# A change to a kernel

A Trainium2 kernel in raw Bass. Each change is traced through the code before it is run; then its result is given, and at the end why.

## The inputs

From the reference program:

~~~python
kernel_name = 'mk_cond_seq_d4_seqx_r8_6e42ae'
~~~

The reference program's inputs, by name, type and shape:

~~~text
x: float32 [32, 32, 256]
itok_B_1_2: int32 [32]
itok_B_17_1546: int32 [32]
_lenS: int32 [32]
L0_cond_W_down: float32 [3, 256, 128]
L0_cond_b_down: float32 [3, 128]
L0_cond_W_up: float32 [3, 128, 256]
L0_cond_b_up: float32 [3, 256]
L0_cond_gamma: float32 [3, 256]
L0_cond_beta: float32 [3, 256]
L1_cond_Wq: float32 [256, 256]
L1_cond_Wk: float32 [256, 256]
L1_cond_Wv: float32 [256, 256]
L1_cond_Wp: float32 [256, 256]
L1_cond_bp: float32 [256]
L1_cond_cW1: float32 [256, 1024]
L1_cond_cb1: float32 [1024]
L1_cond_cW2: float32 [1024, 256]
L1_cond_cb2: float32 [256]
L1_cond_mW1: float32 [512, 1024]
L1_cond_mb1: float32 [1024]
L1_cond_mW2: float32 [1024, 256]
L1_cond_mb2: float32 [256]
L2_cond_W_down: float32 [3, 256, 128]
L2_cond_b_down: float32 [3, 128]
L2_cond_W_up: float32 [3, 128, 256]
L2_cond_b_up: float32 [3, 256]
L2_cond_gamma: float32 [3, 256]
L2_cond_beta: float32 [3, 256]
L3_cond_W_down: float32 [3, 256, 128]
L3_cond_b_down: float32 [3, 128]
L3_cond_W_up: float32 [3, 128, 256]
L3_cond_b_up: float32 [3, 256]
L3_cond_ln_w: float32 [3, 256]
L3_cond_ln_b: float32 [3, 256]
~~~

## The kernel

This version passes the check below. Parts that the changes do not touch are left out, as marked.

~~~python
from contextlib import ExitStack
import concourse.bass as bass
from concourse import mybir
F32 = mybir.dt.float32
F32R = mybir.dt.float32r
I32 = mybir.dt.int32
U32 = mybir.dt.uint32
ALU = mybir.AluOpType
ACT = mybir.ActivationFunctionType
X_AXIS = mybir.AxisListType.X
P = 128
B, S, D = 32, 32, 256
N = B * S
R = 3
KD = D // P
HID = 4 * D
JT = HID // P
HALF = N // 2
G = HALF // P
WB = P // S
WIN = N // P
MESSY = (4, 5)
FULL = WIN - len(MESSY)
PASSES = FULL + 2 * len(MESSY)
ORDER = {0: (0, 1, 2, 3, 6, 7, 4, 5), 2: tuple(range(WIN)), 3: tuple(range(WIN))}
HALF_FULL = 4
LN_EPS = 1e-5
SCALE = float(D) ** -0.5
BD, GAMMA0, BETA0, GAMMA2, BETA2 = (0, 1, 2), 3, 5, 7, 9
PER_ROLE = 11
BP = PER_ROLE * R
CB1, CB2 = BP + KD, BP + KD + JT
MB1, MB2 = CB2 + KD, CB2 + KD + JT
ROWS = MB2 + KD
XSLOTS, YSLOTS, WSLOTS, TSLOTS = 3, 4, 4, 8
LOAD_BANKS = (2, 2, 1, 2, 1, 2, 1, 2)
PROJECT_BANKS, SCORE_BANKS = (0, 4), (2, 7)
PHASES = ((0, HALF), (HALF, HALF), (0, HALF), (HALF, HALF // 2), (HALF + HALF // 2, HALF // 2))
STAGE = 3
def full_column(c):
    return c if c < MESSY[0] else c - len(MESSY)
def row_column(c):
    return FULL + c - MESSY[0] if c in MESSY else full_column(c)
def role_columns(c):
    if c in MESSY:
        return [FULL + 2 * (c - MESSY[0]) + n for n in range(2)]
    return [full_column(c)]
def place_of(layer, c):
    return ORDER[layer].index(c)
def like_done(layer, c):
    return 1 + sum((d in MESSY) == (c in MESSY) for d in ORDER[layer][:place_of(layer, c)])
def passes_of(layer):
    return [(c, column) for c in ORDER[layer] for column in role_columns(c)]
def pass_of(layer, c):
    return [n for n, (d, _) in enumerate(passes_of(layer)) if d == c]
def plan():
    steps = [("order",), ("chunk_vecs",), ("fold_transpose", 0), ("fold_transpose", 1), ("vectors",), ("fold", 0, 0), ("load", 0, 0),
             ("fold", 0, 1), ("fold_low", 0)]
    first = (("up0", 1), ("center0", 2), ("down0", 0), ("load0", -1), ("turn0", 3))
    last_a = (("down2", 0), ("down3", 2), ("center2", 1), ("finish3", 4))
    last_b = (("load2", -1), ("up2", 0), ("turn2", 1), ("up3", 2))
    def tick0(t):
        for name, late in first:
            if 0 <= t - late < WIN:
                steps.append((name[:-1], 0, ORDER[0][t - late]))
    for t in range(7):
        tick0(t)
        if t == 0:
            steps.append(("rest",))
        if t == 2:
            steps.append(("seq_vecs",))
        if t in (2, 4):
            steps.append(("fold", 1, t // 4))
        if t == 5:
            steps.append(("fold_low", 1))
    steps.extend([("split", 0)])
    tick0(7)
    steps.extend([("project", 0)])
    tick0(8)
    steps.extend([("scores", 0)])
    tick0(9)
    steps.extend([("probs", 0), ("values", 0)])
    tick0(10)
    steps.extend([("split", 1), ("mix", 0), ("project", 1), ("weights", 0), ("values", 1), ("weights", 1),
                  ("scores", 1), ("probs", 1), ("weights", 2), ("weights", 3)])
    steps.extend([("hidden", 0, j) for j in range(4)])
    steps.extend([("codes",), ("mix", 1)])
    steps.extend([("hidden", 0, j) for j in range(4, 8)])
    steps.extend([("weights", 4), ("outer", 0, 0), ("weights", 5)])
    for j in range(JT):
        steps.append(("hidden", 1, j))
        if j in (1, 4):
            steps.append(("weights", 6 + (j == 4)))
    steps.extend([("outer", 1, 0), ("weights", 8)])
    for j in range(JT):
        steps.append(("hidden", 2, j))
        if j == 3:
            steps.append(("weights", 9))
    steps.extend([("outer", 2, 0)])
    starts = {0: 0, 1: 1, 2: 2, 3: 3, 4: 6, 5: 7, 6: 11, 7: 12}
    def half_tick(n):
        for name, late in (last_a, last_b)[n % 2]:
            for c, start in starts.items():
                if start == n // 2 - late:
                    steps.append((name[:-1], int(name[-1]), c))
    n = -1
    for phase in (3, 4):
        for unit in [("hidden", phase, j) for j in range(JT)] + [("outer", phase, q) for q in range(4)]:
            steps.append(unit)
            if unit != ("hidden", 3, 0):
                half_tick(n)
                n += 1
    while n < 2 * (starts[WIN - 1] + 5):
        half_tick(n)
        n += 1
    return steps
def build(nc, a, out):
    steps = plan()
    with ExitStack() as ctx:
        at = [(nc.sbuf_base + 31) // 32 * 32]
        def place(name, shape, dt, offset=None):
            size = 4
            for n in shape[1:]:
                size *= n
            size = (size + 31) // 32 * 32
            if offset is None:
                offset = at[0]
                at[0] += size
            return nc.alloc_sbuf_tensor_at(name, shape, dt, offset=offset)
        def sem(name):
            return ctx.enter_context(nc.semaphore(name))
        bank = [ctx.enter_context(nc.psum_tensor(f"bank{b}", [P, 512], F32)) for b in range(8)]
        scratch = at[0]
        roles_i = place("roles_i", [P, B], I32)
        roles = place("roles", [P, B], F32)
        lower = place("lower", [B, B], F32)
        same = place("same", [B, B], F32)
        is_role = place("is_role", [P, R, B], F32)
        more = place("more", [P, R + 1, 8], F32)
        seat = place("seat", [B, P], F32)
        seat2 = place("seat2", [B, P], F32)
        spread = place("spread", [B, 2, P], F32)
        sorts = place("sorts", [B, B], F32)
        at[0] = max(at[0], scratch + 4 * KD * HALF)
        ident = place("ident", [P, P], F32)
        count_row = place("count_row", [P, B], F32)
        four_row = place("four_row", [P, 8], F32)
        tok_col = place("tok_col", [P, 1], F32)
        part_col = place("part_col", [P, 1], F32)
        gelu_first = place("gelu_first", [P, 1], F32)
        part_col2 = place("part_col2", [P, 1], F32)
        row_col = place("row_col", [P, 1], F32)
        seq_col = place("seq_col", [P, 1], F32)
        seq_from = place("seq_from", [P, WB - 1], F32)
        past = place("past", [P, WB - 1], F32)
        power = place("power", [P, 1], F32)
        role_col_i = place("role_col_i", [B, 2], I32)
        role_col = place("role_col", [B, 1], F32)
        role_of = place("role_of", [B, R], F32)
        counts = place("counts", [P, R + 1], F32)
        fours = place("fours", [P, R + 1], F32)
        bounds = place("bounds", [P, R + 1], F32)
        in_four = place("in_four", [B, 1], F32)
        picks = place("picks", [B, 2, R], F32)
        range_of = place("range_of", [B, 2], F32)
        window_of = place("window_of", [B, FULL], F32)
        is_full = place("is_full", [B, 1], F32)
        rows_of = place("rows_of", [B, FULL], F32)
        over = place("over", [P, FULL], F32)
        chunk_role = place("chunk_role", [P, PASSES], F32)
        chunk_role_i = place("chunk_role_i", [P, PASSES], I32)
        taken = place("taken", [B, R], F32)
        left = place("left", [B, R], F32)
        big = place("big", [B, R], F32)
        left_big = place("left_big", [B, R], F32)
# ... lines 176 to 186 left out
        rest_values = place("rest_values", [B, 4], F32)
        from_row_i = place("from_row_i", [P, WIN], U32)
        rest_role = place("rest_role", [P, 2 * WB], F32)
        token_role_i = place("token_role_i", [P, 2], U32)
# ... lines 191 to 232 left out
        hot_rest = place("hot_rest", [P, 2 * WB], F32)
        hot = place("hot", [P, WIN, P], F32R)
        x1T = place("x1T", [P, KD, N], F32)
        cw1_at = at[0]
# ... lines 237 to 307 left out
        rest_ready = sem("rest_ready")
        role_hot_ready = sem("role_hot_ready")
        chunk_vecs_ps = sem("chunk_vecs_ps")
        seq_hot_ready = sem("seq_hot_ready")
        seq_vecs_ps = sem("seq_vecs_ps")
        seq_vecs_ready = sem("seq_vecs_ready")
        code_sorts_ready = sem("code_sorts_ready")
        codes_ps = sem("codes_ps")
        codes_ready = sem("codes_ready")
        normB_ready = sem("normB_ready")
        dots_copied = sem("dots_copied")
        xT_ps = sem("xT_ps")
        xA_ready = sem("xA_ready")
        downA_ps = sem("downA_ps")
        hA_ready = sem("hA_ready")
        hB_ready = sem("hB_ready")
        hA_raw = sem("hA_raw")
        hB_raw = sem("hB_raw")
        hA_kept = sem("hA_kept")
        hB_kept = sem("hB_kept")
        bu_late_ready = sem("bu_late_ready")
        upA_ps = sem("upA_ps")
        varA_ready = sem("varA_ready")
        rstdA_ready = sem("rstdA_ready")
        normA_ready = sem("normA_ready")
        normA_T_ps = sem("normA_T_ps")
        x1_window = sem("x1_window")
        x1_rest = sem("x1_rest")
        zB_ready = sem("zB_ready")
        zB_rest = sem("zB_rest")
        downB_ps = sem("downB_ps")
        upB_ps = sem("upB_ps")
        varB_ready = sem("varB_ready")
        rstdB_ready = sem("rstdB_ready")
        out_ready = sem("out_ready")
        values_ps = sem("values_ps")
        values_ready = sem("values_ready")
        x1_split = sem("x1_split")
        project_ps = sem("project_ps")
        y_ready = sem("y_ready")
        scores_ps = sem("scores_ps")
        dots_ready = sem("dots_ready")
        exp_ready = sem("exp_ready")
        probs_ready = sem("probs_ready")
        mix_ps = sem("mix_ps")
        ao_high = sem("ao_high")
        ao_ready = sem("ao_ready")
        hidden_ps = sem("hidden_ps")
        g_high = sem("g_high")
        g_ready = sem("g_ready")
        outer_ps = sem("outer_ps")
        cms_full_ready = sem("cms_full_ready")
        cms_high = sem("cms_high")
        cms_ready = sem("cms_ready")
        sum_ready = sem("sum_ready")
        x2_ready = sem("x2_ready")
        def lane_a(layer, c):
            return place_of(layer, c) + (WIN if layer else 0)
        def pass_a(layer, c):
            return [n + (PASSES if layer else 0) for n in pass_of(layer, c)]
        def like_a(layer, c):
            return like_done(layer, c) + ((len(MESSY) if c in MESSY else FULL) if layer else 0)
        def chain_bank(layer, c):
            if layer == 0:
                return 4 + place_of(0, c) % 3
            if layer == 2:
                return 4 + c % 2
            return 6 + c % 2 if c < 6 else 2 + c % 2
        def turn_bank(layer, c):
            return 7 if layer == 0 else chain_bank(2, c)
        def ring_bank(phase, j):
            return 2 + j % (3 if phase < 3 else 2)
        def x1_done(c):
            return (x1_rest, like_done(0, c)) if c in MESSY else (x1_window, KD * like_done(0, c))
        def zB_done(c):
            return (zB_rest, like_done(2, c)) if c in MESSY else (zB_ready, like_done(2, c))
        def first_final(c):
            return 1 + sum((c + 1) * P > tok for tok, _ in PHASES[3:])
        def half_of(phase):
            lo, width = PHASES[phase]
            return lo // HALF, slice(lo % HALF, lo % HALF + width)
        def rows(w, t):
            return a[w][t * P:(t + 1) * P, :]
        def four_tiles(w, t):
            return a[w][t * 4 * P:(t + 1) * 4 * P, :].rearrange("(k p) n -> p k n", p=P)
        def wide(slot):
            return stage[slot][:, :]
        def tiled(slot):
            return stage[slot][:, :].rearrange("p (k n) -> p k n", n=D)
        pieces = []
        for t in range(KD):
            pieces.append((rows("L1_cond_cW1", t), wide, [w[:, t, :] for w in cw1]))
        for t in range(2):
            pieces.append((four_tiles("L1_cond_cW2", t), tiled, [w[:, 4 * t:4 * t + 4, :] for w in cw2]))
        for t in range(2 * KD):
            pieces.append((rows("L1_cond_mW1", t), wide, [w[:, t, :] for w in mw1]))
        for t in range(2):
            pieces.append((four_tiles("L1_cond_mW2", t), tiled, [w[:, 4 * t:4 * t + 4, :] for w in mw2]))
        def filling(p):
            return (p + 2) % STAGE, (p + 2) // STAGE + 1
        down_w = {0: "L0_cond_W_down", 2: "L2_cond_W_down", 3: "L3_cond_W_down"}
        up_w = {0: "L0_cond_W_up", 2: "L2_cond_W_up", 3: "L3_cond_W_up"}
        block = ctx.enter_context(nc.Block())
        @block.sync
        def _(sp):
            sp.dma_start(roles_i[:, :], a["itok_B_1_2"].partition_broadcast(P)).then_inc(ids_in, 16)
            sp.dma_start(role_col_i[:, 0:1], a["itok_B_1_2"].rearrange("(b o) -> b o", o=1)).then_inc(ids_in, 16)
            sp.dma_start(role_col_i[:, 1:2], a["itok_B_17_1546"].rearrange("(b o) -> b o", o=1)).then_inc(ids_in, 16)
            for n, pair in enumerate((("L1_cond_Wq", "L1_cond_Wk"), ("L1_cond_Wv", "L1_cond_Wp"))):
                for m, w in enumerate(pair):
                    sp.dma_start(tiled(n)[:, KD * m:KD * (m + 1), :],
                                 a[w].rearrange("(k p) n -> p k n", p=P)).then_inc(stage_in[n], 16)
            def piece(p):
                slot, _ = filling(p)
                src, view, _ = pieces[p]
                if p == 1:
                    sp.wait_ge(wT_ps, 2)
                elif p == 2:
                    sp.wait_ge(fold_ps, KD)
                elif p > 2:
                    sp.wait_ge(w_ready, p - STAGE + 1)
                sp.dma_start(view(slot), src).then_inc(stage_in[slot], 16)
            role = {}
            def load_role(column):
                role[column] = sp.value_load(chunk_role_i[0:1, column:column + 1], min_val=0, max_val=R - 1)
            def adapter_weights(layer, n):
                c, column = passes_of(layer)[n]
                if layer == 3:
                    slot, down, up, done = n % WSLOTS, wdB, wuB, wB_in
                    if n >= WSLOTS:
                        sp.wait_ge(upB_ps, place_of(3, passes_of(3)[n - WSLOTS][0]) + 1)
                else:
                    i = n + (PASSES if layer else 0)
                    slot, down, up, done = i % WSLOTS, wdA, wuA, wA_in
                    if i >= WSLOTS:
                        user, m = (0, i - WSLOTS) if i - WSLOTS < PASSES else (2, i - WSLOTS - PASSES)
                        sp.wait_ge(upA_ps, lane_a(user, passes_of(user)[m][0]) + 1)
                r = role[column]
                sp.dma_start(down[slot][:, :, :],
                             a[down_w[layer]].rearrange("r (k p) n -> r p k n", p=P)[bass.ds(r, 1), :, :, :]
                             .rearrange("r p k n -> (r p) k n")).then_inc(done[slot], 16)
                sp.dma_start(up[slot][:, :],
                             a[up_w[layer]][bass.ds(r, 1), :, :].rearrange("r p n -> (r p) n")).then_inc(done[slot], 16)
            sp.wait_ge(constants, 2)
            for m, w in enumerate(("L0_cond_b_up", "L2_cond_b_up", "L3_cond_b_up")):
                sp.dma_start(bu_rows[0:2 * R, m, :],
                             a[w].unsqueeze(0).to_broadcast([2, R, D])).then_inc(bu_late_in if m else bu_in, 16)
            piece(0)
            sp.wait_ge(chunks_ready, 1)
            for n in range(PASSES):
                if n == FULL:
                    sp.wait_ge(rest_roles_ready, 1)
                load_role(passes_of(0)[n][1])
                adapter_weights(0, n)
                if n == 7:
                    piece(1)
            for name, w in (("gamma3", "L3_cond_ln_w"), ("beta3", "L3_cond_ln_b")):
                sp.dma_start(table[name][:, :, :], a[w].partition_broadcast(P)).then_inc(tables_in, 16)
            piece(2)
            piece(3)
            for n in range(WSLOTS):
                adapter_weights(2, n)
                adapter_weights(3, n)
            for p in range(4, len(pieces)):
                piece(p)
            for n in range(WSLOTS, PASSES):
                adapter_weights(2, n)
                adapter_weights(3, n)
        @block.tensor
        def _(pe):
            read = [None] * 8
            def take(b, done, value):
                if read[b]:
                    pe.wait_ge(*read[b])
                read[b] = (done, value)
            def split_matmul(dst, w, x, first, last):
                pe.matmul(dst, w[0], x[0], start=first, stop=False)
                pe.matmul(dst, w[0], x[1], start=False, stop=False)
                return pe.matmul(dst, w[1], x[0], start=False, stop=last)
            def vectors():
                pe.wait_ge(constants, 2)
                pe.wait_ge(vectors_in, (3 + 4 * KD) * 16)
                pe.wait_ge(mlp_vectors_in, 5 * 16)
                take(0, vectors_ready, 1)
                pe.transpose(bank[0][:, 0:ROWS], vec_rows[:, :], ident[0:ROWS, 0:ROWS]).then_inc(vectors_ps, 1)
            def find_order():
                pe.wait_ge(sorts_ready, 1)
                take(1, rows_in_ready, 1)
                pe.matmul(bank[1][:, 0:FULL], seat[:, :], rows_of[:, :], start=True, stop=True).then_inc(order_ps, 1)
            def rest():
                pe.wait_ge(rest_sorts_ready, 1)
                pe.wait_ge(spread_ready, 1)
                take(0, rest_ready, 1)
                pe.matmul(bank[0][:, 0:4], seat2[:, :], rest_values[:, :], start=True, stop=True)
                pe.matmul(bank[0][:, 8:8 + 2 * WB], spread[:, 0, :], sorts[:, 16:24],
                          start=True, stop=True).then_inc(rest_ps, 1)
            def chunk_vectors():
                pe.wait_ge(role_hot_ready, 1)
                pe.wait_ge(vectors_in, (3 + 4 * KD) * 16)
                take(5, chunk_vecs_ready, 1)
                pe.matmul(bank[5][:, 0:PER_ROLE * FULL], vec_rows[0:PER_ROLE * R, :],
                          role_pick[:, :, :].rearrange("p v c -> p (v c)"), start=True, stop=True).then_inc(chunk_vecs_ps, 1)
            def seq_vectors():
                pe.wait_ge(seq_hot_ready, 1)
                take(0, seq_vecs_ready, 1)
                pe.matmul(bank[0][:, 0:PER_ROLE * 2 * WB], vec_rows[0:PER_ROLE * R, :],
                          seq_pick[:, :, :].rearrange("p v c -> p (v c)"), start=True, stop=True).then_inc(seq_vecs_ps, 1)
            def codes_sorted():
                pe.wait_ge(code_sorts_ready, 1)
                take(6, codes_ready, 1)
                pe.matmul(bank[6][:, 0:B], spread[:, 1, :], sorts[:, :], start=True, stop=True).then_inc(codes_ps, 1)
            def fold_transpose(part):
                pe.wait_ge(constants, 2)
                for n, (slot, half) in ((0, (0, 0)), (1, (0, 1))) if part == 0 else ((2, (1, 0)),):
                    pe.wait_ge(stage_in[slot], 32)
                    take(2 + n, wT_ready, n + 1)
                    for i in range(KD):
                        for t in range(KD):
                            tr = pe.transpose(bank[2 + n][:, t * D + i * P:t * D + (i + 1) * P],
                                              tiled(slot)[:, KD * half + i, t * P:(t + 1) * P], ident[:, :])
                    tr.then_inc(wT_ps, 1)
            def fold(n, m):
                left, right = (("q", "k"), ("v", None))[n]
                if m == 0:
                    take(2 * n + 1, fold_ready, n + 1)
                    pe.wait_ge(wT_ready, 2 + n)
                for t in range(KD):
                    moving = wT[right][:, t, :] if right else tiled(1)[:, KD + t, :]
                    mm = pe.matmul(bank[2 * n + 1][:, m * D:(m + 1) * D], wT[left][:, t, m * P:(m + 1) * P],
                                   moving, start=(t == 0), stop=(t == KD - 1))
                if m == KD - 1:
                    mm.then_inc(fold_ps, 1)
            def load(layer, c):
                if layer:
                    return
                b = LOAD_BANKS[place_of(0, c)]
                n = place_of(0, c)
                take(b, xA_ready, n + 1)
                pe.wait_ge(x_in[n], 16)
                for m in range(KD):
                    tr = pe.transpose(bank[b][:, m * P:(m + 1) * P], x_tok[n][:, m * P:(m + 1) * P], ident[:, :])
                tr.then_inc(xT_ps, 1)
            def down(layer, c):
                b = chain_bank(layer, c)
                if layer == 0:
                    take(b, normA_ready, place_of(0, c) + 1)
                if layer == 3:
                    take(b, normB_ready, c + 1)
                    pe.wait_ge(*zB_done(c))
                    x, wd, w_in, turns, done = zB[c % XSLOTS], wdB, wB_in, pass_of(3, c), downB_ps
                else:
                    i = lane_a(layer, c)
                    if layer == 2:
                        take(b, *zB_done(c))
                    pe.wait_ge(xA_ready, i + 1)
                    x, wd, w_in, turns, done = xA[i % XSLOTS], wdA, wA_in, pass_a(layer, c), downA_ps
                if c == 0:
                    pe.wait_ge(bu_late_ready if layer else bu_ready, 1)
                pe.wait_ge(hot_ready, 1 if c < MESSY[0] else 2)
                for m in range(KD):
                    pe.matmul(bank[b][:, m * P:(m + 1) * P], x[:, m, :], ident[:, :], start=(m == 0), stop=False,
                              is_transpose=True, skip_group_check=True)
                pe.matmul(bank[b][:, 0:D], hot[:, c, :], bu[:, (0, 2, 3).index(layer), :], start=False, stop=True,
                          skip_group_check=True)
                for part, n in enumerate(turns):
                    pe.wait_ge(w_in[n % WSLOTS], 32 * (n // WSLOTS + 1))
                    for k in range(KD):
                        mm = pe.matmul(bank[b][:, D + part * P:D + (part + 1) * P], wd[n % WSLOTS][:, k, :], x[:, k, :],
                                       start=False, stop=(k == KD - 1), skip_group_check=True)
                mm.then_inc(done, 1)
            def up(layer, c):
                dst = bank[chain_bank(layer, c)][:, 0:D]
                if layer == 3:
                    pe.wait_ge(hB_kept if c in MESSY else hB_ready, like_done(3, c))
                    h, wu, turns, done = hB[c % XSLOTS], wuB, pass_of(3, c), upB_ps
                else:
                    i = lane_a(layer, c)
                    pe.wait_ge(hA_kept if c in MESSY else hA_ready, like_a(layer, c))
                    h, wu, turns, done = hA[i % XSLOTS], wuA, pass_a(layer, c), upA_ps
                for part, n in enumerate(turns):
                    mm = pe.matmul(dst, h[:, part, :], wu[n % WSLOTS][:, :], start=False, stop=(n == turns[-1]),
                                   skip_group_check=True)
                mm.then_inc(done, 1)
            def turn(layer, c):
                b, i = turn_bank(layer, c), lane_a(layer, c)
                if layer == 0:
                    take(b, *x1_done(c))
                pe.wait_ge(normA_ready, i + 1)
                for m in range(KD):
                    tr = pe.transpose(bank[b][:, m * P:(m + 1) * P], yA[i % YSLOTS][:, m * P:(m + 1) * P], ident[:, :])
                tr.then_inc(normA_T_ps, 1)
            def values(h):
                pe.wait_ge(fold_ready, 2)
                pe.wait_ge(x1_split, h + 1)
                for q in range(2):
                    take(2 + q, values_ready, 2 * h + q + 1)
                    for n in (2 * q, 2 * q + 1):
                        for k in range(KD):
                            mm = split_matmul(bank[2 + q][:, n % 2 * D:(n % 2 + 1) * D],
                                              [v[:, k, n * P:(n + 1) * P] for v in x1], [v[:, k, :] for v in wvp],
                                              k == 0, k == KD - 1)
                    mm.then_inc(values_ps, 1)
            def pair(base, w, x, done, read_by, h):
                for m in range(KD):
                    take(base + m, read_by, KD * h + m + 1)
                    for k in range(KD):
                        mm = split_matmul(bank[base + m][:, :], [v[:, k, m * P:(m + 1) * P] for v in w],
                                          [v[:, k, :] for v in x], k == 0, k == KD - 1)
                    mm.then_inc(done, 1)
            def project(h):
                pe.wait_ge(fold_ready, 1)
                pe.wait_ge(x1_split, h + 1)
                pair(PROJECT_BANKS[h], wqk, x1, project_ps, y_ready, h)
            def scores(h):
                pe.wait_ge(y_ready, KD * (h + 1))
                take(SCORE_BANKS[h], dots_copied, h + 1)
                for n in range(G):
                    for k in range(KD):
                        mm = pe.matmul(bank[SCORE_BANKS[h]][:, n * P:(n + 1) * P], y_T[:, k, n * P:(n + 1) * P],
                                       x1T[:, k, h * HALF + n * P:h * HALF + (n + 1) * P],
                                       start=(k == 0), stop=(k == KD - 1))
                mm.then_inc(scores_ps, 1)
            def mix(h):
                pe.wait_ge(values_ready, 2 * (h + 1))
                pe.wait_ge(probs_ready, h + 1)
                for m in range(KD):
                    take(m, ao_ready, KD * h + m + 1)
                    for n in range(G):
                        mm = pe.matmul(bank[m][:, n * P:(n + 1) * P], values_tok[h][:, n, m * P:(m + 1) * P],
                                       probs_T[:, n, :], start=True, stop=True)
                    mm.then_inc(mix_ps, 1)
# ... lines 639 to 681 left out
        def _(act):
# ... lines 683 to 694 left out
            def chunk_vectors():
                act.wait_ge(chunk_vecs_ps, 1)
                act.copy(chunk_vecs[:, :, :].rearrange("p v c -> p (v c)"),
                         bank[5][:, 0:PER_ROLE * FULL]).then_inc(chunk_vecs_ready, 1)
            def seq_vectors():
                act.wait_ge(seq_vecs_ps, 1)
                act.copy(seq_vecs[:, :, :].rearrange("p v c -> p (v c)"),
                         bank[0][:, 0:PER_ROLE * 2 * WB]).then_inc(seq_vecs_ready, 1)
            def vectors():
                act.wait_ge(vectors_ps, 1)
                act.copy(vecs[:, :], bank[0][:, 0:ROWS]).then_inc(vectors_ready, 1)
            def fold_transpose(part):
                for n, w in ((0, "q"), (1, "k")) if part == 0 else ((2, "v"),):
                    act.wait_ge(wT_ps, n + 1)
                    act.copy(wT[w][:, :, :].rearrange("p t n -> p (t n)"), bank[2 + n][:, :]).then_inc(wT_ready, 1)
            def fold(n, m):
                if m < KD - 1:
                    return
                act.wait_ge(fold_ps, n + 1)
                act.copy((wqk, wvp)[n][0][:, :, :].rearrange("p k n -> p (k n)"), bank[2 * n + 1][:, :]).then_inc(fold_high, 1)
            def load(layer, c):
                if layer:
                    return
                n = place_of(0, c)
                act.wait_ge(xT_ps, n + 1)
                if n >= XSLOTS:
                    act.wait_ge(downA_ps, n - XSLOTS + 1)
                act.copy(xA[n % XSLOTS][:, :, :].rearrange("p k n -> p (k n)"),
                         bank[LOAD_BANKS[n]][:, 0:D]).then_inc(xA_ready, 1)
            def down(layer, c):
# ... lines 725 to 735 left out
                kind = (0, 2, 3).index(layer)
                if c not in MESSY:
                    act.activation(dst[:, 0, :], bank[chain_bank(layer, c)][:, D:D + P], ACT.Gelu,
                                   bias=chunk_vecs[:, BD[kind], full_column(c):full_column(c) + 1]).then_inc(done, 1)
# ... lines 740 to 745 left out
            def turn0(c):
                if c in MESSY:
                    return
                act.wait_ge(normA_T_ps, place_of(0, c) + 1)
                for m in range(KD):
                    src = bank[turn_bank(0, c)][:, m * P:(m + 1) * P]
                    ins = act.activation(x1T[:, m, c * P:(c + 1) * P], src, ACT.Identity,
                                         bias=chunk_vecs[:, BETA0 + m, full_column(c):full_column(c) + 1],
                                         scale=chunk_vecs[:, GAMMA0 + m, full_column(c):full_column(c) + 1])
                    ins.then_inc(x1_window, 1)
            def turn2(c):
                if c in MESSY:
                    return
                act.wait_ge(normA_T_ps, lane_a(2, c) + 1)
                if c >= XSLOTS:
                    act.wait_ge(downB_ps, c - XSLOTS + 1)
                for m in range(KD):
                    ins = act.activation(zB[c % XSLOTS][:, m, :], bank[turn_bank(2, c)][:, m * P:(m + 1) * P],
                                         ACT.Identity,
                                         bias=chunk_vecs[:, BETA2 + m, full_column(c):full_column(c) + 1],
                                         scale=chunk_vecs[:, GAMMA2 + m, full_column(c):full_column(c) + 1])
                ins.then_inc(zB_ready, 1)
            def values(h):
                for q in range(2):
                    act.wait_ge(values_ps, 2 * h + q + 1)
                    act.copy(values_tok[h][:, 2 * q:2 * q + 2, :].rearrange("p g n -> p (g n)"),
                             bank[2 + q][:, :]).then_inc(values_ready, 1)
            def project(h):
                if h:
                    act.wait_ge(scores_ps, h)
                for m in range(KD):
                    act.wait_ge(project_ps, KD * h + m + 1)
                    act.copy(y_T[:, m, :], bank[PROJECT_BANKS[h] + m][:, :]).then_inc(y_ready, 1)
            def scores(h):
                act.wait_ge(dots_ready, h + 1)
                act.activation(weighed[:, :, :].rearrange("p g n -> p (g n)"),
                               dots[:, :, :].rearrange("p g n -> p (g n)"), ACT.Exp, scale=SCALE).then_inc(exp_ready, 1)
            def mix(h):
                for m in range(KD):
                    act.wait_ge(mix_ps, KD * h + m + 1)
                    act.activation(ao[h][0][:, m, :], bank[m][:, :], ACT.Identity,
                                   bias=vecs[:, BP + m:BP + m + 1]).then_inc(ao_high, 1)
            def hidden(phase, j):
                n, width = phase * JT + j, PHASES[phase][1]
                b = ring_bank(phase, j)
                act.wait_ge(hidden_ps, n + 1)
                bias = vecs[:, (CB1 if phase < 2 else MB1) + j:(CB1 if phase < 2 else MB1) + j + 1]
                if n >= 2:
                    act.wait_ge(g_ready, n - 1)
                act.activation(g_full[n % 2][:, 0:width], bank[b][:, 0:width], ACT.Gelu, bias=bias)
                if phase and j == 0:
                    act.wait_ge(outer_ps, KD * phase)
                act.activation(g[0][:, j, 0:width], bank[b][:, 0:width], ACT.Gelu,
                               bias=bias).then_inc(g_high, 1)
            def outer(phase, part):
                if phase < 2:
                    if phase:
                        act.wait_ge(outer_ps, 2 * KD)
                    for m in range(KD):
                        act.wait_ge(cms_full_ready, KD * phase + m + 1)
                        act.copy(cms[phase][0][:, m, :], cms_full[:, m, :]).then_inc(cms_high, 1)
# ... lines 807 to 814 left out
        def _(dve):
            own = [0]
            def link(ins):
                own[0] += 1
                ins.then_inc(dve_own, 1)
                dve.wait_ge(dve_own, own[0])
            def then(ins):
                own[0] += 1
                ins.then_inc(dve_own, 1)
                dve.wait_ge(dve_own, own[0] - 1)
# ... lines 825 to 879 left out
            def find_order():
                dve.wait_ge(order_ps, 1)
                dve.tensor_scalar(from_row_i[:, 0:FULL], bank[1][:, 0:FULL], tok_col[:, 0:1], None,
                                  ALU.add).then_inc(rows_in_ready, 1)
                link(dve.tensor_scalar(hot_col[:, :], chunk_role[:, 0:FULL], role_row_of[:, 0:1], None, ALU.is_equal))
                dve.tensor_copy(hot[:, 0:MESSY[0], :], hot_col[:, 0:MESSY[0]].unsqueeze(2)
                                .to_broadcast([P, MESSY[0], P])).then_inc(hot_ready, 1)
# ... lines 887 to 913 left out
            def rest():
                dve.wait_ge(rest_ps, 1)
                dve.tensor_scalar(from_row_i[:, FULL:WIN], bank[0][:, 0:2], tok_col[:, 0:1], None,
                                  ALU.add).then_inc(rest_rows_ready, 1)
                link(dve.tensor_scalar(rest_role[:, :], bank[0][:, 8:8 + 2 * WB], 0.0, float(R - 1), ALU.max, ALU.min))
# ... lines 919 to 932 left out
                dve.tensor_copy(hot[:, MESSY[0]:MESSY[1] + 1, :].rearrange("p w (j s) -> p (w j) s", s=S),
                                hot_rest[:, :].unsqueeze(2).to_broadcast([P, 2 * WB, S]))
                dve.tensor_copy(hot[:, MESSY[1] + 1:WIN, :], hot_col[:, MESSY[0]:FULL].unsqueeze(2)
                                .to_broadcast([P, FULL - MESSY[0], P])).then_inc(hot_ready, 1)
            def sort_codes():
                dve.tensor_scalar(full_window[:, :], window_of[:, :], is_full[:, 0:1], None, ALU.mult)
                link(dve.tensor_scalar(full_seat[:, :], count_row[0:B, 0:WB], in_four[:, 0:1], None, ALU.is_equal))
                for lo, first, n in ((0, 0, 4), (24, 4, 2)):
                    ins = dve.tensor_tensor(sorts[:, lo:lo + WB * n].rearrange("p (w j) -> p w j", j=WB),
                                            full_window[:, first:first + n].unsqueeze(2).to_broadcast([B, n, WB]),
                                            full_seat[:, :].unsqueeze(1).to_broadcast([B, n, WB]), ALU.mult)
                ins.then_inc(code_sorts_ready, 1)
            def targets():
                dve.wait_ge(codes_ps, 1)
                link(dve.tensor_copy(codes[:, :], bank[6][:, 0:B]))
                dve.wait_ge(vectors_ready, 1)
                for m in range(KD):
                    ins = dve.tensor_scalar(target[:, m, :], codes[:, :], (part_col, part_col2)[m][:, 0:1],
                                            vecs[:, CB2 + m:CB2 + m + 1], ALU.is_equal, ALU.add)
                ins.then_inc(codes_ready, 1)
            def first_bias():
                dve.wait_ge(bu_in, 16)
                dve.tensor_copy(bu_high[:, 0, :], bu_rows[:, 0, :]).then_inc(bu_high_ready, 1)
                dve.wait_ge(bu_high_ready, 1)
                dve.scalar_tensor_tensor(out=bu[:, 0, :], in0=bu_high[:, 0, :].bitcast(F32), scalar=low_row[:, 0:1],
                                         in1=bu_rows[:, 0, :], op0=ALU.mult, op1=ALU.add).then_inc(bu_ready, 1)
            def fold(n):
                dve.wait_ge(fold_high, n + 1)
                w = (wqk, wvp)[n]
                dve.tensor_tensor(w[1][:, :, :].rearrange("p k n -> p (k n)"), bank[2 * n + 1][:, :],
                                  w[0][:, :, :].rearrange("p k n -> p (k n)").bitcast(F32),
                                  ALU.subtract).then_inc(fold_ready, 1)
            def late_biases():
                dve.wait_ge(bu_late_in, 2 * 16)
                dve.tensor_copy(bu_high[:, 1:R, :], bu_rows[:, 1:R, :]).then_inc(bu_high_ready, 1)
                dve.wait_ge(bu_high_ready, 2)
                dve.scalar_tensor_tensor(out=bu[:, 1:R, :], in0=bu_high[:, 1:R, :].bitcast(F32),
                                         scalar=low_row[:, 0:1], in1=bu_rows[:, 1:R, :],
                                         op0=ALU.mult, op1=ALU.add).then_inc(bu_late_ready, 1)
            def weights(p):
                slot, fill = filling(p)
                _, view, parts = pieces[p]
                if p == 2:
                    late_biases()
                if p == 4:
                    dve.wait_ge(mix_ps, 2 * KD)
                if p == 8:
                    dve.wait_ge(hidden_ps, 2 * JT)
                dve.wait_ge(stage_in[slot], 16 * fill + (16 if slot < 2 else 0))
                dve.tensor_copy(parts[0], view(slot)).then_inc(w_high, 1)
            def moments(y, st, mv, var, k, done):
                link(dve.bn_stats(st[:, k, :], y))
                link(dve.bn_aggr(mv[:, k, :], st[:, k, :]))
                dve.tensor_scalar(var[:, k, 0:1], mv[:, k, 1:2], LN_EPS, None, ALU.add).then_inc(done, 1)
            role = {}
            def load(layer, c):
                if layer == 0:
                    return
                i = lane_a(2, c)
                dve.wait_ge(x2_ready, KD * first_final(c))
                dve.wait_ge(downA_ps, i - XSLOTS + 1)
                dve.tensor_scalar(xA[i % XSLOTS][:, :, :], x1T[:, :, c * P:(c + 1) * P], 0.0, 1.0,
                                  ALU.max, ALU.min).then_inc(xA_ready, 1)
            def down(layer, c):
                if c not in MESSY:
                    return
                if layer == 3:
                    dve.wait_ge(hB_raw, like_done(3, c))
                    h, done = hB[c % XSLOTS], hB_kept
                else:
                    dve.wait_ge(hA_raw, like_a(layer, c))
                    h, done = hA[lane_a(layer, c) % XSLOTS], hA_kept
                h = h[:, :, :].rearrange("p k (j s) -> p (k j) s", s=S)
                dve.tensor_tensor(h, h, keep[:, c - MESSY[0], :, :].rearrange("p k j -> p (k j)").unsqueeze(2)
                                  .to_broadcast([P, 2 * WB, S]), ALU.mult).then_inc(done, 1)
            def turn(layer, c):
                if c not in MESSY:
                    return
                dve.wait_ge(normA_T_ps, lane_a(layer, c) + 1)
# ... lines 1012 to 1024 left out
            def up(layer, c):
                if layer == 3:
                    dve.wait_ge(upB_ps, c + 1)
                    moments(bank[chain_bank(3, c)][:, 0:D], statsB, mvB, rstdB, c % YSLOTS, varB_ready)
                else:
                    i = lane_a(layer, c)
                    k = i % YSLOTS
                    y = bank[chain_bank(layer, c)][:, 0:D]
                    dve.wait_ge(upA_ps, i + 1)
                    moments(y, statsA, mvA, rstdA, k, varA_ready)
            def center(layer, c):
                i = lane_a(layer, c)
                k = i % YSLOTS
                dve.wait_ge(rstdA_ready, i + 1)
                if i >= YSLOTS:
                    dve.wait_ge(normA_T_ps, i - YSLOTS + 1)
                dve.tensor_scalar(yA[k][:, :], bank[chain_bank(layer, c)][:, 0:D], mvA[:, k, 0:1], rstdA[:, k, 1:2],
                                  ALU.subtract, ALU.mult).then_inc(normA_ready, 1)
            def finish(layer, c):
                k = c % YSLOTS
                if c == 0:
                    dve.wait_ge(tables_in, 2 * 16)
                if c in MESSY:
                    if c == MESSY[0]:
                        dve.wait_ge(token_tables_in, 2 * len(MESSY) * 16)
                    gamma, beta = (token_table[name][c - MESSY[0]][:, :] for name in ("gamma3", "beta3"))
                else:
                    r = role[full_column(c)]
                    gamma, beta = (table[name][:, bass.ds(r, 1), :].rearrange("p r n -> p (r n)")
                                   for name in ("gamma3", "beta3"))
                dve.wait_ge(rstdB_ready, c + 1)
                if c >= YSLOTS:
                    dve.wait_ge(out_done[k], 16 * (c // YSLOTS))
                dve.scalar_tensor_tensor(out=yB[k][:, :], in0=bank[chain_bank(3, c)][:, 0:D], scalar=mvB[:, k, 0:1],
                                         in1=gamma, op0=ALU.subtract, op1=ALU.mult).then_inc(normB_ready, 1)
                dve.wait_ge(normB_ready, c + 1)
                dve.scalar_tensor_tensor(out=yB[k][:, :], in0=yB[k][:, :], scalar=rstdB[:, k, 1:2],
                                         in1=beta, op0=ALU.mult, op1=ALU.add).then_inc(out_ready, 1)
            def split(h):
                dve.wait_ge(x1_window, KD * (HALF_FULL if h == 0 else FULL))
                if h:
                    dve.wait_ge(x1_rest, len(MESSY))
                if h:
                    dve.wait_ge(project_ps, KD * h)
                    dve.wait_ge(values_ps, 2 * h)
                src = x1T[:, :, h * HALF:(h + 1) * HALF]
                link(dve.tensor_copy(x1[0][:, :, :], src))
                dve.tensor_tensor(x1[1][:, :, :], src, x1[0][:, :, :].bitcast(F32), ALU.subtract).then_inc(x1_split, 1)
            def scores(h):
                dve.wait_ge(scores_ps, h + 1)
                for q in range(WB):
                    lo, hi = S * q, S * (q + 1)
                    src = bank[SCORE_BANKS[h]][lo:hi, :].rearrange("p (g n) -> p g n", n=P)
                    ins = dve.tensor_copy(dots[lo:hi, :, :], src[:, :, lo:hi])
                ins.then_inc(dots_copied, 1)
                dve.wait_ge(dots_copied, h + 1)
                link(dve.tensor_reduce(peak[:, :], dots[:, :, :], X_AXIS, ALU.max))
                dve.tensor_tensor(dots[:, :, :], dots[:, :, :], peak[:, :].unsqueeze(2).to_broadcast([P, G, S]),
                                  ALU.subtract).then_inc(dots_ready, 1)
            def soften(h):
                dve.wait_ge(exp_ready, h + 1)
                link(dve.tensor_reduce(total[:, :], weighed[:, :, :], X_AXIS, ALU.add))
                link(dve.reciprocal(inv_total[:, :], total[:, :]))
                link(dve.tensor_tensor(probs[:, :, :], weighed[:, :, :],
                                       inv_total[:, :].unsqueeze(2).to_broadcast([P, G, S]), ALU.mult))
                if h:
                    dve.wait_ge(mix_ps, KD * h)
                else:
                    dve.wait_ge(constants, 3)
                for q in range(WB):
                    lo, hi = S * q, S * (q + 1)
                    ins = dve.transpose(probs_T[lo:hi, :, lo:hi], probs[lo:hi, :, :])
                ins.then_inc(probs_ready, 1)
            def mix(h):
                for m in range(KD):
                    dve.wait_ge(ao_high, KD * h + m + 1)
                    dve.scalar_tensor_tensor(out=ao[h][1][:, m, :], in0=bank[m][:, :],
                                             scalar=vecs[:, BP + m:BP + m + 1], in1=ao[h][0][:, m, :].bitcast(F32),
                                             op0=ALU.add, op1=ALU.subtract).then_inc(ao_ready, 1)
            def hidden(phase, j):
                n, width = phase * JT + j, PHASES[phase][1]
                dve.wait_ge(g_high, n + 1)
                dve.tensor_tensor(g[1][:, j, 0:width], g_full[n % 2][:, 0:width], g[0][:, j, 0:width].bitcast(F32),
                                  ALU.subtract).then_inc(g_ready, 1)
                if n < FULL:
                    role[n] = dve.value_load(chunk_role_i[0:1, n:n + 1], min_val=0, max_val=R - 1)
            def outer(phase, part):
                if phase > 2 and part < 3:
                    return
                h = phase % 2
                if phase < 2:
                    if phase:
                        dve.wait_ge(sum_ready, KD)
                    for m in range(KD):
                        dve.wait_ge(outer_ps, KD * phase + m + 1)
                        dve.tensor_tensor(cms_full[:, m, :].rearrange("p (b s) -> p b s", s=S),
                                          bank[m][:, :].rearrange("p (b s) -> p b s", s=S),
                                          target[:, m, h * (B // 2):(h + 1) * (B // 2)].unsqueeze(2).to_broadcast([P, B // 2, S]),
                                          ALU.add).then_inc(cms_full_ready, 1)
                    for m in range(KD):
                        dve.wait_ge(cms_high, KD * phase + m + 1)
                        dve.tensor_tensor(cms[h][1][:, m, :], cms_full[:, m, :], cms[h][0][:, m, :].bitcast(F32),
                                          ALU.subtract).then_inc(cms_ready, 1)
                else:
                    lo, width = PHASES[phase]
                    dve.wait_ge(sum_ready, KD * (lo // HALF + 1))
                    for m in range(KD):
                        dve.wait_ge(outer_ps, KD * phase + m + 1)
                        part = x1T[:, m, lo:lo + width]
                        dve.scalar_tensor_tensor(out=part, in0=bank[m][:, 0:width],
                                                 scalar=vecs[:, MB2 + m:MB2 + m + 1], in1=part,
                                                 op0=ALU.add, op1=ALU.add).then_inc(x2_ready, 1)
            find_windows()
            do = {"order": lambda: (find_order(), sort_rest(), first_bias(), sort_codes()), "fold_low": fold, "rest": rest,
                   "codes": targets,
                  "weights": weights, "load": load, "down": down, "turn": turn, "up": up, "center": center, "finish": finish,
                  "split": split, "scores": scores, "probs": soften, "mix": mix,
                  "hidden": hidden, "outer": outer}
            for name, *args in steps:
                if name in do:
                    do[name](*args)
        @block.gpsimd
        def _(pool):
            own = [0]
            def link(ins):
                own[0] += 1
                ins.then_inc(pool_own, 1)
                pool.wait_ge(pool_own, own[0])
            def iota(dst, pattern, base=0, mult=0):
                return pool.iota(dst, pattern, base=base, channel_multiplier=mult,
                                 allow_small_or_imprecise_dtypes=True)
            iota(part_col[:, :], [[0, 1]], 0, 1)
            iota(seq_from[:, :], [[S, WB - 1]], S, 0)
            iota(third_row[:, :], [[R, PER_ROLE + 1]])
            iota(count_row[:, :], [[1, B]])
            iota(four_row[:, :], [[WB, 8]], WB - 1, 0)
            pool.memset(counts[:, :], 0.0)
            link(pool.memset(bounds[:, :], 0.0))
            pool.memset(bounds[:, R:R + 1], float(FULL))
            iota(row_col[:, :], [[0, 1]], 0, S).then_inc(constants, 1)
            pool.memset(power[:, :], -0.5)
            link(pool.memset(ident[:, :], 0.0))
            pool.memset(bu_rows[:, :, :], 0.0)
            pool.affine_select(out=ident[:, :], in_=ident[:, :], compare_op=ALU.not_equal, fill=1.0, base=0,
                               pattern=[[-1, P]], channel_multiplier=1).then_inc(constants, 1)
            iota(part_col2[:, :], [[0, 1]], P, 1)
            for row, w, n in ((BP, "L1_cond_bp", KD), (CB1, "L1_cond_cb1", JT), (CB2, "L1_cond_cb2", KD),
                              (MB1, "L1_cond_mb1", JT), (MB2, "L1_cond_mb2", KD)):
                pool.dma_start(vec_rows[row:row + n, :], a[w].rearrange("(n p) -> n p", p=P)).then_inc(mlp_vectors_in, 16)
            def weights(p):
                slot, _ = filling(p)
                _, view, parts = pieces[p]
                pool.wait_ge(w_high, p + 1)
                pool.tensor_tensor(parts[1], view(slot), parts[0].bitcast(F32), ALU.subtract).then_inc(w_ready, 1)
            def gather(c):
                n, column = place_of(0, c), row_column(c)
                pool.indirect_dma_start(
                    out=x_tok[n][:, :], out_offset=None, in_=a["x"].rearrange("b s d -> (b s) d"),
                    in_offset=bass.IndirectOffsetOnAxis(ap=from_row_i[:, column:column + 1], axis=0)
                    ).then_inc(x_in[n], 16)
            def find_order():
                pool.wait_ge(rows_in_ready, 1)
                for c in ORDER[0][0:FULL]:
                    gather(c)
                    if c == 3:
                        pool.memset(probs_T[:, :, :], 0.0).then_inc(constants, 1)
            def rest():
                pool.wait_ge(rest_rows_ready, 1)
                for c in MESSY:
                    gather(c)
            def fold_low(n):
                if n == 0:
                    return
                pool.wait_ge(token_roles_ready, 1)
                for name, w in (("gamma3", "L3_cond_ln_w"), ("beta3", "L3_cond_ln_b")):
                    for m in range(len(MESSY)):
                        pool.indirect_dma_start(
                            out=token_table[name][m][:, :], out_offset=None, in_=a[w],
                            in_offset=bass.IndirectOffsetOnAxis(ap=token_role_i[:, m:m + 1], axis=0)
                            ).then_inc(token_tables_in, 16)
            def rstd(var, k, ready, n, done):
                pool.wait_ge(ready, n)
                pool.tensor_tensor(var[:, k, 1:2], var[:, k, 0:1], power[:, :], ALU.pow).then_inc(done, 1)
            def up(layer, c):
                if layer == 3:
                    rstd(rstdB, c % YSLOTS, varB_ready, c + 1, rstdB_ready)
                else:
                    i = lane_a(layer, c)
                    rstd(rstdA, i % YSLOTS, varA_ready, i + 1, rstdA_ready)
            def finish(layer, c):
                column = row_column(c)
                pool.wait_ge(out_ready, c + 1)
                pool.indirect_dma_start(
                    out=out.rearrange("b s d -> (b s) d"),
                    out_offset=bass.IndirectOffsetOnAxis(ap=from_row_i[:, column:column + 1], axis=0),
                    in_=yB[c % YSLOTS][:, :], in_offset=None,
                    bounds_check=N - 1, oob_is_err=False).then_inc(out_done[c % YSLOTS], 16)
            def outer(phase, part):
                if phase < 2:
                    for m in range(KD):
                        pool.wait_ge(cms_full_ready, KD * phase + m + 1)
                        half = x1T[:, m, phase * HALF:(phase + 1) * HALF]
                        pool.tensor_tensor(half, half, cms_full[:, m, :], ALU.add).then_inc(sum_ready, 1)
            do = {"order": find_order, "rest": rest, "fold_low": fold_low, "weights": weights, "up": up, "finish": finish, "outer": outer}
            for name, *args in steps:
                if name in do:
                    do[name](*args)
            for k in range(YSLOTS):
                pool.wait_ge(out_done[k], 16 * len(range(k, WIN, YSLOTS)))
def kernel(**inputs):
    import numpy as np
    import concourse.bacc as bacc
    from concourse.bass_utils import run_bass_kernel_spmd
    nc = bacc.Bacc("TRN2", target_bir_lowering=False, num_devices=1)
    arrays, aps = {}, {}
    for name, value in inputs.items():
        if name == "_lenS":
            continue
        v = np.ascontiguousarray(value)
        arrays[f"in_{name}"] = v
        aps[name] = nc.dram_tensor(f"in_{name}", v.shape, mybir.dt.from_np(v.dtype), kind="ExternalInput").ap()
    out = nc.dram_tensor("out", (B, S, D), F32, kind="ExternalOutput").ap()
    build(nc, aps, out)
    return run_bass_kernel_spmd(nc, [arrays], core_ids=[0]).results[0]["out"]
~~~

## The check

Each version is built for the chip and then run in the instruction-level simulator with its race detector on. The run must end, and the outputs must be finite and agree with the reference within bounds. A version can fail by a data race, a semaphore race, a deadlock, NaN or inf, wrong values, a read of memory that it has not written, or a refusal by the build. The simulator fills memory that was never written with NaN and refuses most reads of bytes that still belong to an earlier tile.

## Change 1, to the kernel above

~~~diff
--- before.py
+++ after.py
@@ -22,7 +22,7 @@
 MESSY = (4, 5)
 FULL = WIN - len(MESSY)
 PASSES = FULL + 2 * len(MESSY)
-ORDER = {0: (0, 1, 2, 3, 6, 7, 4, 5), 2: tuple(range(WIN)), 3: tuple(range(WIN))}
+ORDER = {0: tuple(range(WIN)), 2: tuple(range(WIN)), 3: tuple(range(WIN))}
 HALF_FULL = 4
 LN_EPS = 1e-5
 SCALE = float(D) ** -0.5
@@ -455,7 +455,7 @@
             piece(0)
             sp.wait_ge(chunks_ready, 1)
             for n in range(PASSES):
-                if n == FULL:
+                if passes_of(0)[n] == (MESSY[0], FULL):
                     sp.wait_ge(rest_roles_ready, 1)
                 load_role(passes_of(0)[n][1])
                 adapter_weights(0, n)
~~~

### Trace

1. Hunk one sets `ORDER[0]` to (0,…,7). This alters `place_of(0, c)`, `passes_of(0)`, `lane_a(0, c)`, the slots of `xA`, `hA`, `yA` and `x_tok`, banks 4 to 6 through `chain_bank`, `LOAD_BANKS`, and the pool's `ORDER[0][0:FULL]`. Hunk two moves SP's wait on `rest_roles_ready` from n == FULL to the pass (4, 6).

2. The passes for layer 0 are (0,0), (1,1), (2,2), (3,3), (4,6), (4,7), (5,8), (5,9), (6,4), (7,5). The old test stood at n = 6, while the first messy column is now met at n = 4. `(MESSY[0], FULL)` is (4, 6), so the wait comes before `load_role(6)`. Columns 4 and 5 are also loaded into `role` in this loop, before layers 2 and 3 use them. Hunk two is consistent in itself.

3. Do weight slots and lanes still agree? `pass_of(0, 4)` gives n = 4, 5, hence slots 0, 1. SP waits at n = 4 on `upA_ps` for `lane_a(0, 0) + 1` = 1, and PE waits on `w_in` for 32 * 2. For window 6, n = 8 and the slot is 0. The previous user is pass 4 of window 4, whose lane is 4, so the wait is for 5. The counts follow the new order.

4. Does `split(0)` see windows 0 to 3? `x1_window` is incremented twice per full window, and 2 * 4 = 8 arrives after windows 0, 1, 2, 3. `split(1)` asks for 12 and for `x1_rest` 2. Both values match. `x1_done(6)` is 2 * 5 = 10, with `like_done` counting 0, 1, 2, 3, 6. This count also closes.

5. Which windows does the pool gather? `find_order` runs `for c in ORDER[0][0:FULL]: gather(c)`, and FULL is 6. The old prefix was 0, 1, 2, 3, 6, 7. The new prefix is 0, 1, 2, 3, 4, 5. First trip: c = 0, n = 0, column 0. Trip c = 3: column 3, then the `probs_T` memset. Trip c = 4: n = 4, `row_column(4)` = 6 + 4 - 4 = 6. Last trip c = 5: n = 5, column 7.

6. Who writes `from_row_i[:, 6:8]`? DVE's `find_order` writes `from_row_i[:, 0:FULL]`, columns 0 to 5, and increments `rows_in_ready`. Columns 6 and 7 are written by DVE's `rest()`: `from_row_i[:, FULL:WIN]`, which increments `rest_rows_ready`. The pool gathers 4 and 5 after `pool.wait_ge(rows_in_ready, 1)` alone. Its wait on `rest_rows_ready` stands later, in its own `rest()`.

7. Could another edge order that read with the write? DVE's write waits on `rest_ps`, from PE's `rest()`, which waits on `rest_sorts_ready` and `spread_ready`. PE has also passed `load` of places 0 and 1 there, so on `x_in[0]` and `x_in[1]`, the gathers of windows 0 and 1. Nothing there depends on gather 4 or 5. In the other direction the pool has no wait between `rows_in_ready` and those gathers. The index read and the DVE write on columns 6 and 7 are therefore unordered both ways. If the read comes first, the index is unwritten and the row address is outside `x`.

8. What does the second round do? Pool `rest()` runs `for c in MESSY: gather(c)`, writing `x_tok[4]` and `x_tok[5]` again with `x_in[4]` and `x_in[5]` reaching 32. The Trainium skill's page "DMA: Bandwidth & Descriptors" states that two DMAs are not ordered by sharing a queue, and that two in flight on one semaphore can fill each other's count. PE's `pe.wait_ge(x_in[n], 16)` can thus pass while the second gather still writes the tile that PE transposes.

9. Which windows lack a gather? `gather(6)` and `gather(7)` have no caller left. PE's `load(0, 6)` has n = 6 and waits on `x_in[6]` for 16, which no printed line increments. If execution gets that far, PE stops there, and `xT_ps`, `xA_ready` and the rest of the chain stop too.

10. Other places: `load` banks by place are 1 and 2 as before, `chain_bank` rotates by place with `take` on the preceding place's `normA_ready`, and `hot_ready` 2 is awaited for c >= 4. Bodies of `down`, `turn`, `rest`, `outer` and `sort_rest` are partly left out, and nothing here rests on them.

11. Ranking: the unordered access to `from_row_i[:, 6:8]` exists on every schedule and comes long before PE reaches place 6. The hang is certain but later. An unwritten index read depends on whether gather 4 is issued before DVE's `rest()`. The forecast is a failure by data race, with the out-of-bounds or unwritten read as the nearest alternative.

Verdict before the run: it fails with a data race (chance of passing: 2 in 100).

### Result

The version read memory that it had not written, or went out of bounds.

~~~text
RuntimeError: Attempt to read data for sbuf tensor from_row_i_102 (id: 59) accessed memory that's uninitialized
~~~

## Trying a fix

Step 7 found it: `from_row_i_102` is the index tile, and its columns 6 and 7 are read before DVE's `rest()` writes them. The repair must keep windows 4 and 5 out of `find_order` and restore 6 and 7, which step 9 found missing.

~~~diff
--- before.py
+++ after.py
@@ -1185,5 +1185,5 @@
             def find_order():
                 pool.wait_ge(rows_in_ready, 1)
-                for c in ORDER[0][0:FULL]:
+                for c in [w for w in ORDER[0] if w not in MESSY]:
                     gather(c)
                     if c == 3:
~~~

The first loop gathers windows 0, 1, 2, 3, 6 and 7 through columns 0 to 5, and `rest()` gathers 4 and 5 after `rest_rows_ready`. Each `x_in[n]` then reaches 16 once. The messy windows now run at places 4 and 5, after the `seq_vecs` step, and weight slots, banks and counts follow the places. The remaining risk is a left-out line of `down`, `turn` or `rest` that relies on the messy windows coming last. Chance of passing: 84 in 100.

The patched version passed the check.

The pass bears out step 7 for the unwritten read: windows 4 and 5 now wait for `rest_rows_ready`, and 6 and 7 are gathered again. The patch cures the fault and keeps the new `ORDER[0]`; it was not run on a chip. Given up is gathering in place order, since 6 and 7 are issued before 4 and 5. The left-out lines that the forecast feared did not break the check.

## Why change 1 failed

The rule is in the code: an index column must be written before the gather that reads it. The old order kept it by position, because the prefix `ORDER[0][0:FULL]` ended just before the messy windows.

A chip would be harmed too (not run): the gather could take stale bytes as row numbers, and PE would stop, at the latest, at `x_in[6]`, which no printed line increments, a hang by the printed code alone.

The trace in hindsight. Steps 5 to 7 reached the right lines; step 11 ranked them wrongly. It put the unordered access first as existing "on every schedule" and made the unwritten read depend on whether gather 4 comes before DVE's `rest()`, without following that order. The printed code leans one way: after `rows_in_ready` the pool has only gathers and one memset before window 4. DVE must still do its `hot_col` compare and `hot` copy, `sort_rest()`, `first_bias()` with its wait on `bu_in`, `sort_codes()`, and `fold(0)` with its wait on `fold_high`, and then `rest()` waits on `rest_ps` from PE. The read was therefore likely to find the columns empty, and the run stopped on an unwritten read.

Step 7 says the row address "is outside `x`"; that is unsupported, since the message reports an uninitialized read and a chip's stale bytes could be any number. Step 10 is loose about `chain_bank`: the banks rotate by three, so from place 3 on `take` waits for the `normA_ready` of three places earlier, not of the preceding place. The hang of step 9 and the double gather of step 8 follow from the failing version's printed lines and are absent from the patched version.

To carry over. When an order tuple is permuted, check every slice of it and every test by position, such as `ORDER[0][0:FULL]` and `n == FULL`, for members that need a later semaphore or that drop out, and compare how far the reader and the writer of the index still have to go before choosing between a race and an unwritten read.
